# A change to a kernel

A Trainium2 kernel in raw Bass. Each change is traced through the code before it is run; then its result is given, and at the end why.

## The inputs

From the reference program:

~~~python
kernel_name = 'mk_adaln_ffn_d1_seqx_r4_92a0b3'
~~~

The reference program's inputs, by name, type and shape:

~~~text
x: float32 [2, 1024, 256]
cond_512: float32 [2, 128]
L0_cond_weight: float32 [256, 256]
L0_cond_bias: float32 [256]
L0_cond_affine_w: float32 [256, 128]
L0_cond_affine_b: float32 [256]
L0_ffn_gate_w: float32 [256, 8]
L0_ffn_sw_gate: float32 [256, 256]
L0_ffn_sw_up: float32 [256, 256]
L0_ffn_sw_down: float32 [256, 256]
L0_ffn_ew_gate: float32 [8, 256, 256]
L0_ffn_ew_up: float32 [8, 256, 256]
L0_ffn_ew_down: float32 [8, 256, 256]
~~~

## The kernel

This version passes the check below. Parts that the changes do not touch are left out, as marked.

~~~python
from contextlib import ExitStack
import concourse.bass as bass
from concourse import mybir
P = 128
F32 = mybir.dt.float32
F32R = mybir.dt.float32r
BF16 = mybir.dt.bfloat16
I32 = mybir.dt.int32
U32 = mybir.dt.uint32
ALU = mybir.AluOpType
ACT = mybir.ActivationFunctionType
AX_X = mybir.AxisListType.X
CLAMP = 256.0
STYLE_DIM = 128
GAIN = float(STYLE_DIM) ** -0.5
DEMOD_EPS = 1e-8
TOPW_EPS = 1e-20
TOP = 2
OUT_OF_RANGE = float(1 << 20)
FAR_BELOW = -3e38
def adaln_moe_ffn(nc, xT, x_rows, small, ffn_w, out, batches, n_experts):
    T, C = x_rows.shape
    KC = C // P
    F = C
    FFN_W = 2 * F + C
    E = n_experts
    NF = E + 1
    TILES = T // P
    GT = 4
# ... lines 30 to 36 stand in the diff
    BEHIND = FRONT + ROUTED
    STEPS = TILES + ROUTED
    R = 3
# ... lines 40 to 45 stand in the diff
    for name, n in (("affT", C), ("condT", batches), ("affb", KC), ("bias", KC), ("gate", KC * E), ("WT", KC * C)):
        col[name] = slice(at, at + n)
        at += n
    SMALL = at
    HEAD = col["WT"].start
    y_rows = nc.dram_tensor("y_rows", (T, C), F32).ap()
    z_rows = nc.dram_tensor("z_rows", (TOP * T, C), F32).ap()
    with ExitStack() as ctx:
        def sb(name, shape, dt=F32):
            return ctx.enter_context(nc.sbuf_tensor(name, shape, dt))
        def sem(name):
            return ctx.enter_context(nc.semaphore(name))
        def sems(name, n):
            return [sem(f"{name}{i}") for i in range(n)]
        w_hi = sb("w_hi", [P, NF, KC, FFN_W], F32R)
        w_lo = sb("w_lo", [P, NF, KC, FFN_W], F32R)
        w_raw = sb("w_raw", [P, 2, KC, FFN_W])
        base = sb("base", [P, TILES, KC, P])
# ... lines 64 to 69 left out
        z_in = w_raw[:, :, :, :].rearrange("p a k n -> p (a k n)")[:, 0:ZR * TOP * C].rearrange(
            "p (n c m) -> p n c m", n=ZR, c=TOP)
# ... lines 72 to 74 left out
        rank = sb("rank", [P, TILES, E])
        below = sb("below", [P, P], BF16)
        ones_b = sb("ones_b", [P, P], BF16)
        member = sb("member", [P, TILES + 1, E], BF16)
        escan = sb("escan", [P, 2, E // 2 + E])
        iota_row = sb("iota_row", [P, P, PAIRS], BF16)
        iota_slot = sb("iota_slot", [P, SLOTS, PAIRS], BF16)
        iota_map = sb("iota_map", [P, MAPPED])
        iota_pair = sb("iota_pair", [P, PAIRS], BF16)
        part = sb("part", [P, 1])
# ... lines 85 to 91 stand in the diff
            small_sb = ws1("small_sb", [P, SMALL])
            W_sq = ws1("W_sq", [P, KC, C])
            styles = ws1("styles", [P, KC, batches])
            styles_sq = ws1("styles_sq", [P, KC, batches])
            demod = ws1("demod", [P, KC, batches])
            dem = ws1("dem", [P, 3, KC, batches])
            x_raw = ws1("x_raw", [P, 2, KC, GT * P])
            x_mod = ws1("x_mod", [P, 2, KC, GT * P])
            y_row = ws1("y_row", [P, 2, GT, C])
        prob = sb("prob", [P, TILES, E])
        tmp = sb("tmp", [P, TILES, E])
        hit = sb("hit", [P, TOP, TILES, E])
        posh = sb("posh", [P, TOP, TILES, E])
        stat = sb("stat", [P, 5, TILES])
        e_pair = sb("e_pair", [P, TOP, TILES])
        tiles_i = sb("tiles_i", [P, E], I32)
        pos = sb("pos", [P, PAIRS])
        pos_i = sb("pos_i", [P, 3, PAIRS], I32)
        pos_lo = sb("pos_lo", [P, PAIRS], BF16)
        pos_hi = sb("pos_hi", [P, PAIRS], BF16)
        one_lo = sb("one_lo", [P, P, PAIRS], BF16)
        one_hi = sb("one_hi", [P, SLOTS, PAIRS], BF16)
        pay = sb("pay", [P, 2, SLOTS, PAIRS], BF16)
        slot_f = sb("slot_f", [P, 4, SLOTS])
        emap_c = sb("emap_c", [P, MAPPED, E])
        emap_f = sb("emap_f", [P, MAPPED])
        packs = sb("packs", [P, 2, TURNS])
        packs_i = sb("packs_i", [P, TURNS], I32)
        bank = [ctx.enter_context(nc.psum_tensor(f"bank{i}", [P, 512], F32)) for i in range(8)]
        gu = bank[0:R]
        t1_ps = bank[3][:, 0:C].rearrange("p (k m) -> p k m", k=KC)
        t2_ps = bank[4][:, 0:C].rearrange("p (k m) -> p k m", k=KC)
        z_ps = bank[5][:, 0:C]
        logit_bank = bank[6]
        logit_ps = logit_bank[:, 0:TILES * E].rearrange("p (t e) -> p t e", t=TILES)
        misc_ps = bank[7]
        style_ps = misc_ps[:, 0:KC * batches].rearrange("p (k b) -> p k b", k=KC)
        demod_ps = misc_ps[:, KC * batches:2 * KC * batches].rearrange("p (k b) -> p k b", k=KC)
        BEFORE, SLOT_AT = 16, 16 + (TILES + 1) * E
        before_ps = misc_ps[:, BEFORE:SLOT_AT].rearrange("p (t e) -> p t e", e=E)
        slot_ps = misc_ps[:, SLOT_AT:SLOT_AT + 2 * SLOTS].rearrange("p (a s) -> p a s", a=2)
        y_ps = [[bank[0], bank[1]], [bank[2], bank[3]]]
        rows_ps = [bank[4], bank[5]]
        head_in = sem("head_in")
        W_in = sem("W_in")
        xT_in = [sems("xT_in_even", KC), sems("xT_in_odd", KC)]
        w_in = sems("w_in", 2)
        base_in = sems("base_in", R)
        consts = sem("consts")
        iotas = sem("iotas")
# ... lines 142 to 149 left out
        y_biased = sem("y_biased")
        y_clipped = sem("y_clipped")
        rows_mm = sem("rows_mm")
        rows_copied = sem("rows_copied")
# ... lines 154 to 161 stand in the diff
        member_done = sem("member_done")
        before_mm = sem("before_mm")
        one_hot_done = sem("one_hot_done")
        slots_mm = sem("slots_mm")
# ... lines 166 to 188 left out
        affT, condT, affb, biasT = (small_sb[:, col[n]] for n in ("affT", "condT", "affb", "bias"))
        WT = small_sb[:, col["WT"]].rearrange("p (k o) -> p k o", k=KC)
        gate_w = small_sb[:, col["gate"]].rearrange("p (k e) -> p k e", k=KC)
        x_rows_v = x_rows.rearrange("(n p) c -> p n c", p=P)
# ... lines 193 to 198 stand in the diff
        def shared_tile(n):
            return n if n < FRONT else n - ROUTED
        def slot_tile(n):
            return n - FRONT
        def is_step(n):
            return not isinstance(n, int) or n < STEPS
        def walk(eng, iteration):
            for n in range(LOOP[0]):
                iteration(n, n % R, n // R)
            with eng.Fori(LOOP[0] // R, LOOP[1] // R) as turn:
                for j in range(R):
                    iteration(turn * R + j, j, turn)
# ... lines 211 to 219 stand in the diff
            def load_x(g):
                for k in range(KC):
# ... lines 222 to 236 stand in the diff
                if t >= ZR:
                    sp.wait_ge(fin2, t - ZR + 1)
                sp.dma_start(z_in[:, t % ZR, :, :], z_v[:, t, :, :]).then_inc(z_back[t % ZR], 16)
            def store(t):
                sp.wait_ge(fin2, t + 1)
                sp.dma_start(out_v[:, t, :], base_rows[:, t, :]).then_inc(stored, 16)
            for t in range(ZR):
                load_z(t)
            for t in range(TILES):
                store(t)
                if t + ZR < TILES:
                    load_z(t + ZR)
            sp.wait_ge(stored, 16 * TILES)
        @block.gpsimd
        def _(pool):
# ... lines 252 to 255 left out
                               base=0, pattern=[[-1, P]], channel_multiplier=1).then_inc(consts, 1)
            pool.wait_ge(W_in, 16)
            pool.tensor_tensor(W_sq[:, :, :], WT, WT, ALU.mult).then_inc(W_sq_done, 1)
            for e in range(E):
# ... lines 260 to 266 stand in the diff
            pool.iota(iota_pair[:, :], [[1, PAIRS]], base=1, channel_multiplier=0,
                      allow_small_or_imprecise_dtypes=True)
            pool.iota(part[:, :], [[0, 1]], base=0, channel_multiplier=1,
                      allow_small_or_imprecise_dtypes=True)
            pool.wait_ge(iotas, 1)
            pool.affine_select(out=below[:, :], in_=ones_b[:, :], compare_op=ALU.is_gt, fill=0.0,
                               base=0, pattern=[[1, P]], channel_multiplier=-1).then_inc(iotas, 1)
            def split_w(f):
# ... lines 275 to 288 stand in the diff
                                   f32(xT_s[:, n % R, 0, :, :]), ALU.subtract).then_inc(shared_lo_done, 1)
            def add_shared(n):
                t = shared_tile(n)
                pool.wait_ge(z_read, n + 1)
                pool.wait_ge(base_in[t % R], 16 * (t // R + 1))
                pool.tensor_tensor(base_rows[:, t, :], z_sb[:, n % R, :], base_rows[:, t, :],
                                   ALU.add).then_inc(shared_added, 1)
# ... lines 296 to 302 left out
            def scatter(n):
                pool.wait_ge(z_read, n + 1)
                r = slot_tile(n)
                pool.indirect_dma_start(z_rows, bass.IndirectOffsetOnAxis(ap=slot_s[:, r:r + 1], axis=0),
                                        z_sb[:, n % R, :], None, bounds_check=TOP * T - 1,
# ... lines 308 to 313 stand in the diff
                if n + 2 * R < BEHIND and n >= FRONT:
                    gather(n + 2 * R)
                if routed(n):
                    scatter(n)
                else:
                    add_shared(n)
                if n == 1:
                    split_w(6)
                if n == INDICES + 1:
                    pool.wait_ge(slots_done, 1)
                    for slot in range(2):
# ... lines 325 to 331 stand in the diff
                    pool.wait_ge(slots_done, 2)
        @block.scalar
# ... lines 334 to 349 stand in the diff
                    act.activation(base[:, g * GT:(g + 1) * GT, k, :],
                                   y_ps[g % 2][k][:, :].rearrange("p (t m) -> p t m", t=GT), ACT.Identity,
                                   bias=biasT[:, k:k + 1],
                                   scale=demod[:, k, batch_of(g):batch_of(g) + 1]).then_inc(y_biased, 1)
            def copy_rows(g):
                if g >= 2:
                    act.wait_ge(y_stored[g % 2], 16 * (g // 2))
                for h in range(2):
# ... lines 358 to 382 stand in the diff
                if routed(n):
                    act.wait_ge(t1_mm, slot_tile(n) + 1)
                    source = t1_ps
                else:
                    act.wait_ge(y_clipped, GROUPS)
                    source = base[:, shared_tile(n), :, :]
                if not isinstance(n, int) or n >= R:
                    act.wait_ge(gu_mm, n - R + 1)
                act.copy(xT_s[:, slot, 0, :, :], source).then_inc(xT_hi_done, 1)
            def silu(n, slot):
                act.wait_ge(gu_mm, n + 1)
                if not isinstance(n, int) or n >= R:
# ... lines 395 to 405 left out
            def read_z(n, slot, turn):
                act.wait_ge(down_mm, n + 1)
                if not isinstance(n, int) or FRONT + R <= n < BEHIND + R:
                    act.wait_ge(z_out[slot], (turn - FRONT // R) * 16)
                elif n >= R:
                    act.wait_ge(shared_added, shared_tile(n - R) + 1)
                act.copy(z_sb[:, slot, :], z_ps).then_inc(z_read, 1)
            def iteration(n, slot, turn):
                aT_hi(n)
                if is_step(n + 3):
                    xT_hi(n + 3, slot)
                if is_step(n + 2):
                    silu(n + 2, (slot + 2) % R)
# ... lines 419 to 436 stand in the diff
        @block.vector
        def _(dve):
            count = [0]
            def link(ins):
                count[0] += 1
                ins.then_inc(rt, 1)
                dve.wait_ge(rt, count[0])
            def scale_x(g):
                for k in range(KC):
                    dve.wait_ge(xT_in[g % 2][k], 16 * (g // 2 + 1))
                    if g >= 2:
                        dve.wait_ge(cond_mm, (g - 1) * KC)
                    dve.tensor_scalar(x_mod[:, g % 2, k, :], x_raw[:, g % 2, k, :],
                                      styles[:, k, batch_of(g):batch_of(g) + 1], None,
                                      ALU.mult).then_inc(x_scaled, 1)
            def clip_y(g):
                dve.wait_ge(y_biased, (g + 1) * KC)
                dve.tensor_scalar(base[:, g * GT:(g + 1) * GT, :, :], base[:, g * GT:(g + 1) * GT, :, :],
                                  CLAMP, -CLAMP, ALU.min, ALU.max).then_inc(y_clipped, 1)
            def split_w(f):
# ... lines 457 to 463 stand in the diff
                ins = dve.tensor_scalar(styles[:, k, :], style_ps[:, k, :], GAIN, affb[:, k:k + 1],
                                        ALU.mult, ALU.add)
            link(ins)
            dve.tensor_tensor(styles_sq[:, :, :], styles[:, :, :], styles[:, :, :], ALU.mult).then_inc(styles_done, 1)
            scale_x(0)
            v, root, c = (dem[:, i, :, :] for i in range(3))
            dve.wait_ge(demod_mm, 1)
            dve.tensor_scalar(v, demod_ps, DEMOD_EPS, None, ALU.add).then_inc(demod_done, 1)
            dve.wait_ge(demod_sqrt, 1)
            dve.reciprocal(demod[:, :, :], root).then_inc(demod_done, 1)
            dve.wait_ge(demod_done, 2)
            dve.tensor_tensor(c, demod[:, :, :], demod[:, :, :], ALU.mult).then_inc(demod_done, 1)
            dve.wait_ge(demod_done, 3)
            dve.scalar_tensor_tensor(out=c, in0=c, scalar=-0.5, in1=v, op0=ALU.mult, op1=ALU.mult).then_inc(demod_done, 1)
# ... lines 478 to 523 stand in the diff
                link(dve.reciprocal(rsum, rsum))
                dve.tensor_tensor(w_pair[:, :, :], e_pair[:, :, :],
                                  rsum.unsqueeze(1).broadcast_to([P, TOP, TILES]), ALU.mult).then_inc(weights_done, 1)
            def positions():
                H = E // 2
                dve.wait_ge(before_mm, 1)
                link(dve.tensor_scalar(tiles_i[:, :], before_ps[:, TILES, :], float(P - 1), None, ALU.add))
                link(dve.tensor_scalar(tiles_i[:, :], tiles_i[:, :], 7, None, ALU.logical_shift_right))
                link(dve.tensor_copy(escan[:, 0, H:], tiles_i[:, :]))
                es = 0
                for d in (1, 2, 4):
                    link(dve.tensor_tensor(escan[:, 1 - es, H:], escan[:, es, H:], escan[:, es, H - d:H + E - d], ALU.add))
                    es = 1 - es
# ... lines 537 to 546 stand in the diff
                link(dve.tensor_scalar(pos_i[:, 2, :], pos_i[:, 0, :], 7, None, ALU.logical_shift_right))
                dve.tensor_copy(pos_lo[:, :], pos_i[:, 1, :])
                link(dve.tensor_copy(pos_hi[:, :], pos_i[:, 2, :]))
                return es
            over_slots = lambda m: m.unsqueeze(1).broadcast_to([P, SLOTS, PAIRS])
            def one_hot_tiles():
                link(dve.tensor_tensor(one_hi[:, :, :], iota_slot[:, :, :], over_slots(pos_hi[:, :]), ALU.is_equal))
                dve.tensor_tensor(pay[:, 0, :, :], one_hi[:, :, :], over_slots(iota_pair[:, :]), ALU.mult).then_inc(one_hot_done, 1)
                dve.tensor_scalar(pay[:, 1, :, :], one_hi[:, :, :], part[:, 0:1], None, ALU.mult).then_inc(one_hot_done, 1)
            def one_hot_rows(a, b):
                dve.tensor_tensor(one_lo[:, a:b, :], iota_row[:, a:b, :],
                                  pos_lo[:, :].unsqueeze(1).broadcast_to([P, b - a, PAIRS]),
                                  ALU.is_equal).then_inc(one_hot_done, 1)
            def slot_indices():
                for slot in range(2):
                    dve.wait_ge(y_stored[slot], 16 * (GROUPS // 2))
                dve.wait_ge(slots_mm, 1)
                link(dve.tensor_copy(slot_f[:, 1, :], slot_ps[:, 1, :]))
                link(dve.scalar_tensor_tensor(out=slot_f[:, 0, :], in0=slot_ps[:, 0, :], scalar=float(P),
                                              in1=slot_f[:, 1, :], op0=ALU.mult, op1=ALU.add))
                link(dve.tensor_scalar(slot_f[:, 2, :], slot_f[:, 0, :], float(T + P), float(-T), ALU.is_ge, ALU.mult))
                link(dve.scalar_tensor_tensor(out=slot_f[:, 2, :], in0=slot_f[:, 0, :], scalar=float(-P),
                                              in1=slot_f[:, 2, :], op0=ALU.add, op1=ALU.add))
                dve.tensor_scalar(slot_g[:, :], slot_f[:, 2, :], 0.0, None, ALU.max).then_inc(slots_done, 1)
                link(dve.tensor_scalar(slot_f[:, 3, :], slot_f[:, 0, :], float(P), OUT_OF_RANGE, ALU.is_lt, ALU.mult))
                dve.scalar_tensor_tensor(out=slot_s[:, :], in0=slot_f[:, 0, :], scalar=float(-P),
                                         in1=slot_f[:, 3, :], op0=ALU.add, op1=ALU.add).then_inc(slots_done, 1)
            def expert_map(es):
                H = E // 2
                link(dve.tensor_tensor(emap_c[:, :, :], iota_map[:, :].unsqueeze(2).broadcast_to([P, MAPPED, E]),
                                       escan[:, es, H:].unsqueeze(1).broadcast_to([P, MAPPED, E]), ALU.is_ge))
                link(dve.tensor_reduce(emap_f[:, :], emap_c[:, :, :], AX_X, ALU.add))
                link(dve.tensor_scalar(emap_f[:, :], emap_f[:, :], float(E - 1), 1.0, ALU.min, ALU.add))
                at_step = lambda j: emap_f[:, (j // R) * R:(j // R) * R + ROUTED].rearrange(
                    "p (t r) -> p t r", r=R)[:, :, j % R]
                link(dve.scalar_tensor_tensor(out=packs[:, 0, :], in0=at_step(4), scalar=16.0, in1=at_step(3),
                                              op0=ALU.mult, op1=ALU.add))
                link(dve.scalar_tensor_tensor(out=packs[:, 1, :], in0=packs[:, 0, :], scalar=16.0, in1=at_step(2),
                                              op0=ALU.mult, op1=ALU.add))
                link(dve.scalar_tensor_tensor(out=packs[:, 0, :], in0=packs[:, 1, :], scalar=16.0, in1=at_step(1),
                                              op0=ALU.mult, op1=ALU.add))
                dve.scalar_tensor_tensor(out=packs_i[:, :], in0=packs[:, 0, :], scalar=16.0, in1=at_step(0),
                                         op0=ALU.mult, op1=ALU.add).then_inc(emap_done, 1)
            def xT_lo(n, slot):
                dve.wait_ge(xT_hi_done, n + 1)
                dve.tensor_tensor(xT_s[:, slot, 1, :, :], t1_ps, f32(xT_s[:, slot, 0, :, :]),
                                  ALU.subtract).then_inc(routed_lo_done, 1)
            def product(n, slot):
                dve.wait_ge(silu_done, n + 1)
                dve.tensor_tensor(hidden[:, 1, slot, :], gu[slot][:, F:2 * F], hidden[:, 0, slot, :],
                                  ALU.mult).then_inc(product_done, 1)
            def aT_lo(n):
                dve.wait_ge(aT_hi_done, n + 1)
                dve.tensor_tensor(aT[:, 1, :, :], t2_ps, f32(aT[:, 0, :, :]), ALU.subtract).then_inc(aT_lo_done, 1)
            def add_choices(t):
                dve.wait_ge(z_back[t % ZR], 16 * (t // ZR + 1))
                dve.wait_ge(shared_added, t + 1)
                dve.scalar_tensor_tensor(out=base_rows[:, t, :], in0=z_in[:, t % ZR, 0, :], scalar=w_pair[:, 0, t:t + 1],
                                         in1=base_rows[:, t, :], op0=ALU.mult, op1=ALU.add).then_inc(fin1, 1)
# ... lines 606 to 625 stand in the diff
                aT_lo(n)
                if is_step(n + 3) and routed(n + 3):
                    xT_lo(n + 3, slot)
                if is_step(n + 2):
# ... lines 630 to 642 stand in the diff
                add_choices(t)
        @block.tensor
        def _(pe):
            def three_pass(out_ap, s_hi, s_lo, m_hi, m_lo, first, last):
# ... lines 647 to 650 left out
            for k in range(KC):
                ins = pe.matmul(style_ps[:, k, :], affT[:, k * P:(k + 1) * P], condT, start=True, stop=True)
            ins.then_inc(style_mm, 1)
            def demod_sums():
                pe.wait_ge(W_sq_done, 1)
                pe.wait_ge(styles_done, 1)
                for o in range(KC):
                    for k in range(KC):
                        ins = pe.matmul(demod_ps[:, o, :], W_sq[:, k, o * P:(o + 1) * P], styles_sq[:, k, :],
                                        start=(k == 0), stop=(k == KC - 1))
                ins.then_inc(demod_mm, 1)
            def cond(g):
                for o in range(KC):
                    if g >= 2:
                        pe.wait_ge(y_biased, (g - 2) * KC + o + 1)
                    for k in range(KC):
                        pe.wait_ge(x_scaled, g * KC + k + 1)
                        ins = pe.matmul(y_ps[g % 2][o][:, :], WT[:, k, o * P:(o + 1) * P], x_mod[:, g % 2, k, :],
                                        start=(k == 0), stop=(k == KC - 1))
                    ins.then_inc(cond_mm, 1)
            def rows(g):
                pe.wait_ge(y_clipped, g + 1)
                for h in range(2):
                    if g >= 1:
                        pe.wait_ge(rows_copied, 2 * (g - 1) + h + 1)
                    for j in range(2):
                        for k in range(KC):
                            ins = pe.transpose(rows_ps[h][:, j * C + k * P:j * C + (k + 1) * P],
                                               base[:, g * GT + 2 * h + j, k, :], ident[:, :])
                    ins.then_inc(rows_mm, 1)
            def logits(g):
                for t in range(g * GT, (g + 1) * GT):
                    for k in range(KC):
                        ins = pe.matmul(logit_bank[:, t * E:(t + TILES) * E].rearrange("p (t e) -> p t e", t=TILES),
                                        base[:, t, k, :], gate_w[:, k, :].unsqueeze(1).broadcast_to([P, TILES, E]),
                                        start=(k == 0), stop=(k == KC - 1))
                ins.then_inc(logit_mm, 1)
            pe.wait_ge(W_in, 16)
            demod_sums()
            pe.wait_ge(consts, 2)
            cond(0)
            cond(1)
            for g in range(GROUPS):
                rows(g)
                logits(g)
                if g + 2 < GROUPS:
                    cond(g + 2)
            def t1(n, slot, turn):
                pe.wait_ge(gathered[slot], (turn - FRONT // R + 1) * 16)
                if not isinstance(n, int) or n > FRONT:
                    pe.wait_ge(routed_lo_done, slot_tile(n))
                for k in range(KC):
                    ins = pe.transpose(t1_ps[:, k, :], x_in_sb[:, slot, k * P:(k + 1) * P], ident[:, :])
                ins.then_inc(t1_mm, 1)
# ... lines 705 to 707 left out
            def unpack():
                word = pe.snap(pack)
                return [nc.s_assert_within(pe.snap((word >> (4 * j)) & 15), 1, E,
                                          skip_runtime_bounds_check_because="expert_map() bounds them to 1..E")
                        for j in range(R + 2)]
            def gate_up(n, slot, f):
# ... lines 714 to 717 left out
                if not isinstance(n, int) or n >= R:
                    pe.wait_ge(product_done, n - R + 1)
                for k in range(KC):
                    ins = three_pass(gu[slot][:, :].unsqueeze(1), xT_s[:, slot, 0, k, :], xT_s[:, slot, 1, k, :],
                                     w_hi[:, bass.ds(f, 1), k, 0:2 * F], w_lo[:, bass.ds(f, 1), k, 0:2 * F],
                                     k == 0, k == KC - 1)
                ins.then_inc(gu_mm, 1)
            def t2(n, slot):
                pe.wait_ge(product_done, n + 1)
                if not isinstance(n, int) or n >= 1:
                    pe.wait_ge(aT_lo_done, n)
                for k in range(KC):
                    ins = pe.transpose(t2_ps[:, k, :], hidden[:, 1, slot, k * P:(k + 1) * P], ident[:, :])
                ins.then_inc(t2_mm, 1)
            def down(n, f):
                pe.wait_ge(aT_lo_done, n + 1)
                if not isinstance(n, int) or n >= 1:
                    pe.wait_ge(z_read, n)
                for k in range(KC):
                    ins = three_pass(z_ps.unsqueeze(1), aT[:, 0, k, :], aT[:, 1, k, :],
                                     w_hi[:, bass.ds(f, 1), k, 2 * F:FFN_W], w_lo[:, bass.ds(f, 1), k, 2 * F:FFN_W],
# ... lines 739 to 745 stand in the diff
                    ins = pe.matmul(before_ps[:, t + 1:TILES + 1, :], ones_b[:, :],
                                    member[:, t, :].unsqueeze(1).broadcast_to([P, behind, E]),
                                    start=False, stop=(t == TILES - 1))
                ins.then_inc(before_mm, 1)
            def invert():
                pe.wait_ge(one_hot_done, 4)
                for q in range(PAIRS):
                    ins = pe.matmul(slot_ps, one_lo[:, :, q], pay[:, :, :, q],
                                    start=(q == 0), stop=(q == PAIRS - 1))
                ins.then_inc(slots_mm, 1)
            def iteration(n, slot, turn, experts):
                t2(n, slot)
                if is_step(n + 3) and routed(n + 3):
                    t1(n + 3, slot, turn + 1)
                if is_step(n + 2):
                    gate_up(n + 2, (slot + 2) % R, experts[slot + 2])
                if slot == 0 and routed(n) and (not isinstance(n, int) or n + R < FRONT + ROUTED):
                    load_pack(turn - FRONT // R + 1)
                down(n, experts[slot])
# ... lines 765 to 770 stand in the diff
            gate_up(0, 0, 0)
            gate_up(1, 1, 0)
            prefixes()
            pe.wait_ge(rows_copied, 2 * GROUPS)
            routed_from, routed_to = FRONT // R, BEHIND // R
            for n in range(FRONT - R):
                iteration(n, n % R, n // R, [0] * (R + 2))
                if n == INVERT:
                    invert()
# ... lines 780 to 786 stand in the diff
            with pe.Fori(routed_from + 1, routed_to - 1) as turn:
                experts = unpack()
                for j in range(R):
                    iteration(turn * R + j, j, turn, experts)
# ... lines 791 to 793 left out
            for turn in range(routed_to, -(-STEPS // R)):
                shared_turn(turn)
_OUT = "out_dram"
def kernel(**inputs):
# ... lines 798 to 802 left out
    B, L, C = x.shape
    E = a["L0_ffn_gate_w"].shape[1]
# ... lines 805 to 809 left out
    ffn = ffn.reshape(E + 1, C // P, P, ffn.shape[2]).transpose(0, 2, 1, 3)
    arrays = {"xT": x.reshape(4, B * L // 4, C // P, P).transpose(0, 2, 3, 1), "x_rows": x.reshape(B * L, C),
              "small": small, "ffn_w": ffn}
# ... lines 813 to 817 left out
    adaln_moe_ffn(nc, out=out, batches=B, n_experts=E, **aps)
    r = run_bass_kernel_spmd(nc, [arrays], core_ids=[0])
    return r.results[0][_OUT].reshape(B, L, C)
~~~

## The check

Each version is built for the chip and then run in the instruction-level simulator with its race detector on. The run must end, and the outputs must be finite and agree with the reference within bounds. A version can fail by a data race, a semaphore race, a deadlock, NaN or inf, wrong values, a read of memory that it has not written, or a refusal by the build. The simulator fills memory that was never written with NaN and refuses most reads of bytes that still belong to an earlier tile.

## Change 1, to the kernel above

~~~diff
--- before.py
+++ after.py
@@ -30,7 +30,7 @@
     GROUPS = TILES // GT
     PAIRS = TOP * TILES
     ROUTED = PAIRS + E - 1
-    SLOTS = 48
+    SLOTS = ROUTED + 1
     TURNS = ROUTED // 3
     MAPPED = ROUTED + 3
     FRONT = 9
@@ -40,6 +40,7 @@
     INVERT = 2
     INDICES = 3
     ZR = 6
+    POOL_SPLITS, DVE_SPLITS = (0, 2, 4, 6), (1, 3, 5, 7, 8)
     LOOP = (FRONT + R, BEHIND - R)
     assert FRONT % R == 0 and ROUTED % R == 0 and KC == 2 and GROUPS == 4 and SLOTS >= ROUTED
     at, col = 0, {}
@@ -85,7 +86,6 @@
         slot_g = sb("slot_g", [P, SLOTS], U32)
         slot_s = sb("slot_s", [P, SLOTS], U32)
         less = sb("less", [P, TILES, E])
-        picked = sb("picked", [P, TOP, TILES])
         w_pair = sb("w_pair", [P, TOP, TILES])
         with ExitStack() as stage1:
             ws1 = lambda name, shape, dt=F32: stage1.enter_context(nc.sbuf_tensor(name, shape, dt))
@@ -154,8 +154,8 @@
         y_stored = sems("y_stored", 2)
         logit_mm = sem("logit_mm")
         w_hi_done = sem("w_hi_done")
-        w_lo_even = sem("w_lo_even")
-        w_lo_odd = sem("w_lo_odd")
+        w_lo_pool = sem("w_lo_pool")
+        w_lo_dve = sem("w_lo_dve")
         rt = sem("rt")
         exp_ready = sem("exp_ready")
         exp_done = sem("exp_done")
@@ -193,6 +193,7 @@
         out_v = out.rearrange("(n p) c -> p n c", p=P)
         y_v = y_rows.rearrange("(n p) c -> p n c", p=P)
         z_v = z_rows.rearrange("(a n p) c -> p n a c", p=P, a=TOP)
+        PICKS = (slice(0, 2 * GT), slice(2 * GT, 3 * GT), slice(3 * GT, TILES))
         batch_of = lambda g: g // (GROUPS // batches)
         def routed(n):
             return not isinstance(n, int) or FRONT <= n < BEHIND
@@ -211,9 +212,9 @@
             for n in range(LOOP[1], STEPS):
                 iteration(n, n % R, n // R)
         def wait_split(eng, f):
-            eng.wait_ge(w_lo_even, f // 2 + 1)
-            if f >= 1:
-                eng.wait_ge(w_lo_odd, (f + 1) // 2)
+            eng.wait_ge(w_lo_pool, sum(i <= f for i in POOL_SPLITS))
+            if f >= DVE_SPLITS[0]:
+                eng.wait_ge(w_lo_dve, sum(i <= f for i in DVE_SPLITS))
         block = ctx.enter_context(nc.Block())
         @block.sync
         def _(sp):
@@ -222,15 +223,27 @@
                     if g >= 2:
                         sp.wait_ge(x_scaled, (g - 2) * KC + k + 1)
                     sp.dma_start(x_raw[:, g % 2, k, :], xT[g, k]).then_inc(xT_in[g % 2][k], 16)
+            def load_w(f):
+                if f >= 2:
+                    sp.wait_ge(w_hi_done, f - 1)
+                    wait_split(sp, f - 2)
+                sp.dma_start(w_raw[:, f % 2, :, :], ffn_w[f]).then_inc(w_in[f % 2], 16)
             def store_y(g):
                 sp.wait_ge(rows_copied, 2 * g + 2)
                 sp.dma_start(y_v[:, g * GT:(g + 1) * GT, :], y_row[:, g % 2, :, :]).then_inc(y_stored[g % 2], 16)
             sp.dma_start(small_sb[:, 0:HEAD], small[:, 0:HEAD]).then_inc(head_in, 16)
             sp.dma_start(small_sb[:, HEAD:SMALL], small[:, HEAD:SMALL]).then_inc(W_in, 16)
+            load_x(0)
+            load_x(1)
+            load_w(0)
+            load_w(1)
+            load_x(2)
+            load_x(3)
             for g in range(GROUPS):
-                load_x(g)
-            for g in range(GROUPS):
+                load_w(g + 2)
                 store_y(g)
+            for f in range(GROUPS + 2, NF):
+                load_w(f)
             for slot in range(R):
                 sp.wait_ge(z_out[slot], 16 * (ROUTED // R))
             def load_z(t):
@@ -260,7 +273,6 @@
                 pool.memset(rank[:, :, e:e + 1], float(E - e))
             pool.memset(ones_b[:, :], 1.0)
             pool.memset(member[:, TILES, :], 0.0)
-            pool.memset(picked[:, 0, :], 0.0)
             pool.memset(escan[:, :, :], 0.0).then_inc(iotas, 1)
             pool.iota(iota_map[:, :], [[1, MAPPED]], base=0, channel_multiplier=0,
                       allow_small_or_imprecise_dtypes=True)
@@ -275,14 +287,13 @@
                 pool.wait_ge(w_in[f % 2], 16 * (f // 2 + 1))
                 pool.wait_ge(w_hi_done, f + 1)
                 pool.tensor_tensor(w_lo[:, f, :, :], w_raw[:, f % 2, :, :], f32(w_hi[:, f, :, :]),
-                                   ALU.subtract).then_inc(w_lo_even, 1)
+                                   ALU.subtract).then_inc(w_lo_pool, 1)
             pool.iota(iota_row[:, :, :], [[1, P], [0, PAIRS]], base=0, channel_multiplier=0,
                       allow_small_or_imprecise_dtypes=True).then_inc(iotas, 1)
             split_w(0)
             pool.iota(iota_slot[:, :, :], [[1, SLOTS], [0, PAIRS]], base=0, channel_multiplier=0,
                       allow_small_or_imprecise_dtypes=True).then_inc(iotas, 1)
             split_w(2)
-            split_w(4)
             def shared_lo(n):
                 pool.wait_ge(xT_hi_done, n + 1)
                 pool.tensor_tensor(xT_s[:, n % R, 1, :, :], base[:, shared_tile(n), :, :],
@@ -308,6 +319,7 @@
                                         oob_is_err=False).then_inc(z_out[n % R], 16)
             for n in range(R):
                 shared_lo(n)
+            split_w(4)
             for n in range(STEPS):
                 if is_step(n + 3) and not routed(n + 3):
                     shared_lo(n + 3)
@@ -325,7 +337,6 @@
                         pool.wait_ge(y_stored[slot], 16 * (GROUPS // 2))
                     for m in range(FRONT, FRONT + R):
                         gather(m)
-                    split_w(8)
                 if FRONT - R <= n < FRONT:
                     gather(n + 2 * R)
                 if n == FRONT - 1:
@@ -334,16 +345,9 @@
         def _(act):
             act.wait_ge(consts, 1)
             act.activation(warm[:, :], ones[:, :], ACT.Sqrt)
-            def load_w(f):
-                if f >= 2:
-                    act.wait_ge(w_hi_done, f - 1)
-                    wait_split(act, f - 2)
-                act.dma_start(w_raw[:, f % 2, :, :], ffn_w[f]).then_inc(w_in[f % 2], 16)
             def split_w(f):
                 act.wait_ge(w_in[f % 2], 16 * (f // 2 + 1))
                 act.copy(w_hi[:, f, :, :], w_raw[:, f % 2, :, :]).then_inc(w_hi_done, 1)
-                if 1 <= f < 7:
-                    load_w(f + 1)
             def bias_y(g):
                 for k in range(KC):
                     act.wait_ge(cond_mm, g * KC + k + 1)
@@ -358,25 +362,19 @@
                     act.wait_ge(rows_mm, 2 * g + h + 1)
                     act.copy(y_row[:, g % 2, 2 * h:2 * h + 2, :],
                              rows_ps[h][:, :].rearrange("p (t c) -> p t c", t=2)).then_inc(rows_copied, 1)
-            for k in range(KC):
-                act.wait_ge(xT_in[0][k], 16)
-            load_w(0)
-            load_w(1)
             act.wait_ge(demod_done, 1)
             act.activation(dem[:, 1, :, :], dem[:, 0, :, :], ACT.Sqrt).then_inc(demod_sqrt, 1)
             act.wait_ge(demod_done, 5)
             bias_y(0)
             split_w(0)
             bias_y(1)
+            copy_rows(0)
             split_w(1)
-            copy_rows(0)
+            bias_y(2)
+            copy_rows(1)
             split_w(2)
-            bias_y(2)
             split_w(3)
-            copy_rows(1)
-            split_w(4)
             bias_y(3)
-            split_w(5)
             copy_rows(2)
             copy_rows(3)
             def xT_hi(n, slot):
@@ -419,18 +417,16 @@
                     if not routed(n + 2):
                         load_base(n + 2)
                 read_z(n, slot, turn)
-                if isinstance(n, int) and n in (0, 2, 4):
-                    split_w(6 + n // 2)
-                if isinstance(n, int) and n == 3:
-                    load_w(8)
-                if isinstance(n, int) and n == FRONT - R - 1:
-                    act.wait_ge(exp_ready, 2)
-                    act.activation(prob[:, :, :], less[:, :, :], ACT.Exp).then_inc(exp_done, 1)
-                    act.activation(e_pair[:, :, :], picked[:, :, :], ACT.Exp).then_inc(exp_done, 1)
+                if isinstance(n, int) and n in (1, 3, 4):
+                    split_w({1: 6, 3: 7, 4: 8}[n])
             for n in range(R):
                 xT_hi(n, n)
+            split_w(4)
+            act.wait_ge(exp_ready, len(PICKS))
+            act.activation(prob[:, :, :], less[:, :, :], ACT.Exp).then_inc(exp_done, 1)
             silu(0, 0)
             silu(1, 1)
+            split_w(5)
             load_base(0)
             load_base(1)
             walk(act, iteration)
@@ -457,7 +453,7 @@
                 dve.wait_ge(w_in[f % 2], 16 * (f // 2 + 1))
                 dve.wait_ge(w_hi_done, f + 1)
                 dve.tensor_tensor(w_lo[:, f, :, :], w_raw[:, f % 2, :, :], f32(w_hi[:, f, :, :]),
-                                  ALU.subtract).then_inc(w_lo_odd, 1)
+                                  ALU.subtract).then_inc(w_lo_dve, 1)
             dve.wait_ge(head_in, 16)
             dve.wait_ge(style_mm, 1)
             for k in range(KC):
@@ -478,46 +474,39 @@
             dve.wait_ge(demod_done, 4)
             dve.scalar_tensor_tensor(out=demod[:, :, :], in0=c, scalar=1.5, in1=demod[:, :, :],
                                      op0=ALU.add, op1=ALU.mult).then_inc(demod_done, 1)
-            scale_x(1)
-            clip_y(0)
-            scale_x(2)
-            clip_y(1)
-            split_w(1)
-            scale_x(3)
-            clip_y(2)
-            split_w(3)
-            clip_y(3)
-            split_w(5)
-            bc = lambda s: s.unsqueeze(2).broadcast_to([P, TILES, E])
-            mx, total, key, rsum = (stat[:, i, :] for i in range(4))
-            second = picked[:, 1, :]
-            def logits_less_max():
-                dve.wait_ge(logit_mm, GROUPS)
-                link(dve.tensor_reduce(mx, logit_ps, AX_X, ALU.max))
-                dve.tensor_tensor(less[:, :, :], logit_ps, bc(mx), ALU.subtract).then_inc(exp_ready, 1)
-                dve.wait_ge(exp_ready, 1)
-            def lowest(n):
-                h = hit[:, n, :, :]
-                link(dve.tensor_reduce(key, h, AX_X, ALU.max))
-                link(dve.tensor_tensor(h, h, bc(key), ALU.is_equal))
-            def pick_first():
-                link(dve.scalar_tensor_tensor(out=hit[:, 0, :, :], in0=less[:, :, :], scalar=0.0,
-                                              in1=rank[:, :, :], op0=ALU.is_equal, op1=ALU.mult))
-                lowest(0)
-            def pick_second():
-                link(dve.scalar_tensor_tensor(out=tmp[:, :, :], in0=hit[:, 0, :, :], scalar=FAR_BELOW,
-                                              in1=less[:, :, :], op0=ALU.mult, op1=ALU.add))
-                dve.tensor_reduce(second, tmp[:, :, :], AX_X, ALU.max).then_inc(exp_ready, 1)
-                dve.wait_ge(exp_ready, 2)
-                link(dve.tensor_tensor(hit[:, 1, :, :], tmp[:, :, :], bc(second), ALU.is_equal))
-                link(dve.tensor_tensor(hit[:, 1, :, :], hit[:, 1, :, :], rank[:, :, :], ALU.mult))
-                lowest(1)
-            def members():
-                dve.tensor_tensor(member[:, 0:TILES, :], hit[:, 0, :, :], hit[:, 1, :, :],
-                                  ALU.add).then_inc(member_done, 1)
+            def pick(tiles):
+                n = tiles.stop - tiles.start
+                bc = lambda m: m.unsqueeze(2).broadcast_to([P, n, E])
+                mx, second, key = (stat[:, i, tiles] for i in range(3))
+                first_hit, second_hit = hit[:, 0, tiles, :], hit[:, 1, tiles, :]
+                under, others, ranks = less[:, tiles, :], tmp[:, tiles, :], rank[:, tiles, :]
+                def lowest(h):
+                    link(dve.tensor_reduce(key, h, AX_X, ALU.max))
+                    link(dve.tensor_tensor(h, h, bc(key), ALU.is_equal))
+                dve.wait_ge(logit_mm, tiles.stop // GT)
+                link(dve.tensor_reduce(mx, logit_ps[:, tiles, :], AX_X, ALU.max))
+                dve.tensor_tensor(under, logit_ps[:, tiles, :], bc(mx), ALU.subtract).then_inc(exp_ready, 1)
+                dve.wait_ge(exp_ready, PICKS.index(tiles) + 1)
+                link(dve.scalar_tensor_tensor(out=first_hit, in0=under, scalar=0.0, in1=ranks,
+                                              op0=ALU.is_equal, op1=ALU.mult))
+                lowest(first_hit)
+                link(dve.scalar_tensor_tensor(out=others, in0=first_hit, scalar=FAR_BELOW, in1=under,
+                                              op0=ALU.mult, op1=ALU.add))
+                link(dve.tensor_reduce(second, others, AX_X, ALU.max))
+                link(dve.tensor_tensor(second_hit, others, bc(second), ALU.is_equal))
+                link(dve.tensor_tensor(second_hit, second_hit, ranks, ALU.mult))
+                lowest(second_hit)
+                dve.tensor_tensor(member[:, tiles, :], first_hit, second_hit, ALU.add).then_inc(member_done, 1)
+            over_pairs = lambda m: m.rearrange("p t e -> p (t e)").unsqueeze(1).broadcast_to([P, TOP, TILES * E])
+            hit_flat = hit[:, :, :, :].rearrange("p a t e -> p a (t e)")
             def pair_weights():
-                dve.wait_ge(exp_done, 2)
+                total, rsum = stat[:, 3, :], stat[:, 4, :]
+                dve.wait_ge(exp_done, 1)
                 link(dve.tensor_reduce(total, prob[:, :, :], AX_X, ALU.add))
+                link(dve.tensor_tensor(posh[:, :, :, :].rearrange("p a t e -> p a (t e)"), hit_flat,
+                                       over_pairs(prob[:, :, :]), ALU.mult))
+                link(dve.tensor_reduce(e_pair[:, :, :].rearrange("p a t -> p (a t)"),
+                                       posh[:, :, :, :].rearrange("p a t e -> p (a t) e"), AX_X, ALU.add))
                 link(dve.tensor_tensor(rsum, e_pair[:, 0, :], e_pair[:, 1, :], ALU.add))
                 link(dve.scalar_tensor_tensor(out=rsum, in0=total, scalar=TOPW_EPS, in1=rsum,
                                               op0=ALU.mult, op1=ALU.add))
@@ -537,10 +526,8 @@
                 first_tile = escan[:, es, H - 1:H + E - 1]
                 link(dve.scalar_tensor_tensor(out=tmp[:, :, :], in0=first_tile.unsqueeze(1).broadcast_to([P, TILES, E]),
                                               scalar=float(P), in1=before_ps[:, 0:TILES, :], op0=ALU.mult, op1=ALU.add))
-                link(dve.tensor_tensor(posh[:, :, :, :].rearrange("p a t e -> p a (t e)"),
-                                       hit[:, :, :, :].rearrange("p a t e -> p a (t e)"),
-                                       tmp[:, :, :].rearrange("p t e -> p (t e)").unsqueeze(1).broadcast_to([P, TOP, TILES * E]),
-                                       ALU.mult))
+                link(dve.tensor_tensor(posh[:, :, :, :].rearrange("p a t e -> p a (t e)"), hit_flat,
+                                       over_pairs(tmp[:, :, :]), ALU.mult))
                 link(dve.tensor_reduce(pos[:, :], posh[:, :, :, :].rearrange("p a t e -> p (a t) e"), AX_X, ALU.add))
                 link(dve.tensor_copy(pos_i[:, 0, :], pos[:, :]))
                 dve.tensor_scalar(pos_i[:, 1, :], pos_i[:, 0, :], P - 1, None, ALU.bitwise_and)
@@ -606,20 +593,19 @@
                 dve.wait_ge(fin1, t + 1)
                 dve.scalar_tensor_tensor(out=base_rows[:, t, :], in0=z_in[:, t % ZR, 1, :], scalar=w_pair[:, 1, t:t + 1],
                                          in1=base_rows[:, t, :], op0=ALU.mult, op1=ALU.add).then_inc(fin2, 1)
-            es_at = []
             def routing(n):
                 if n == 0:
-                    es_at.append(positions())
-                    one_hot_tiles()
-                elif n == 1:
-                    dve.wait_ge(iotas, 3)
                     one_hot_rows(0, P // 2)
                     one_hot_rows(P // 2, P)
+                elif n == 1:
+                    split_w(5)
                 elif n == INDICES:
                     slot_indices()
                 elif n == INDICES + 1:
-                    expert_map(es_at[0])
+                    expert_map(es)
                     split_w(7)
+                elif n == INDICES + 2:
+                    split_w(8)
                 elif n == FRONT - 1:
                     pair_weights()
             def iteration(n, slot, turn):
@@ -630,13 +616,23 @@
                     product(n + 2, (slot + 2) % R)
                 if isinstance(n, int) and n < FRONT:
                     routing(n)
+            scale_x(1)
+            clip_y(0)
+            scale_x(2)
+            clip_y(1)
+            scale_x(3)
+            split_w(1)
+            clip_y(2)
             dve.wait_ge(iotas, 4)
-            logits_less_max()
-            pick_first()
-            pick_second()
-            members()
+            pick(PICKS[0])
+            split_w(3)
+            clip_y(3)
+            pick(PICKS[1])
+            pick(PICKS[2])
             product(0, 0)
             product(1, 1)
+            es = positions()
+            one_hot_tiles()
             walk(dve, iteration)
             dve.wait_ge(weights_done, 1)
             for t in range(TILES):
@@ -739,7 +735,7 @@
                                      k == 0, k == KC - 1)
                 ins.then_inc(down_mm, 1)
             def prefixes():
-                pe.wait_ge(member_done, 1)
+                pe.wait_ge(member_done, len(PICKS))
                 pe.matmul(before_ps, below[:, :], member[:, :, :], start=True, stop=False)
                 for t in range(TILES):
                     behind = TILES - t
@@ -765,6 +761,8 @@
             def shared_turn(turn, ahead=None):
                 experts = [0] * R + (ahead[0:2] if ahead else [0, 0])
                 for j in range(R):
+                    if turn * R + j == FRONT - 2:
+                        wait_split(pe, NF - 1)
                     if turn * R + j < STEPS:
                         iteration(turn * R + j, j, turn, experts)
             wait_split(pe, 0)
@@ -780,7 +778,6 @@
             pe.wait_ge(emap_done, 1)
             load_pack(0)
             experts = unpack()
-            wait_split(pe, NF - 1)
             shared_turn(routed_from - 1, experts)
             for j in range(R):
                 iteration(FRONT + j, j, routed_from, experts)
~~~

### Trace

1. The diff, hunk by hunk.
- `SLOTS` 48 → `ROUTED + 1`: resizes `iota_slot`, `one_hi`, `pay`, `slot_*` and `slot_ps` in bank 7.
- `POOL_SPLITS`/`DVE_SPLITS`: new tables.
- `picked` is removed, with its memset.
- `w_lo_even/odd` become `w_lo_pool/dve`; `wait_split` is recounted.
- `PICKS`: tile slices 0:8, 8:12, 12:16.
- SP: `load_w` moves here from ACT and `load_x` is reordered; touches `w_raw`, `x_raw`, `w_in`.
- Pool: splits 0, 2, 4, 6 at new places; split 8 goes.
- ACT: new order of `split_w`, `bias_y`, `copy_rows`; one Exp into `prob` after `exp_ready` 3.
- DVE: `pick` replaces four functions; touches `stat`, `hit`, `tmp`, `less`, `member`, bank 6. `pair_weights` forms `e_pair` from `prob` and `hit` through `posh`. Splits 1, 3, 5, 7, 8, `positions` and `one_hot_tiles` move.
- PE: `prefixes` waits for `member_done` 3; `wait_split(pe, NF - 1)` moves before step 7.

2. Constants. GROUPS 4 and GT 4 give TILES 16 and PAIRS 32. Splits up to f = 8 mean NF 9, so E is 8. KC 2 gives C 256. ROUTED is 39, SLOTS 40, MAPPED 42. Bank 7 use: SLOT_AT = 16 + 17·8 = 152, ending at 232 of 512. Positions fill at most 39 tiles, so `pos_hi` is at most 38. The smaller SLOTS holds.

3. Do the split counts match their issue order? Pool issues 0, 2, 4, 6; DVE issues 1, 3, 5, then 7 in step 4 and 8 in step 5. `load_w(2)` asks pool ≥ 1. `load_w(5)` asks f-2 = 3: pool ≥ 2, dve ≥ 2. `load_w(8)` asks f-2 = 6: pool ≥ 4, dve ≥ 3. Each names the last reader of that `w_raw` half, and one engine increments each semaphore. The counts close.

4. Can the new orders lock? SP runs x0, x1, w0, w1, x2, x3, w2, y0, w3, y1, w4, y2, w5, y3, w6, w7, w8.
- `load_x(3)` needs `x_scaled` 4, from `scale_x(1)`, early on DVE.
- `load_w(3)` needs `w_hi_done` 2 and dve 1. ACT's `split_w(1)` follows `copy_rows(0)`, and DVE's `split_w(1)` follows `scale_x(3)`, which needs `cond_mm` 4. No cycle.
- DVE `split_w(3)` needs `w_hi_done` 4; ACT reaches split 3 before `bias_y(3)`, without needing `clip_y(3)`.
- Late: ACT split 7 in step 3 needs w7, hence dve 3, DVE step 1. ACT split 8 in step 4 needs pool 4, Pool step 1. PE's wait before step 7 needs dve 5, DVE step 5.
All of these advance.

5. PE's moved wait: step 7 calls `gate_up(9)` with `experts[3]`, the first routed expert, and the wait precedes it. Step 6's `gate_up(8)` uses expert 0. That covers the first dynamic use of the weights.

6. Arithmetic of `pick` and `pair_weights`. `hit` is one-hot after `lowest`; `prob` = exp(l − max); the masked sum gives 1 and exp(second). `stat` rows 0 to 2 serve the picks, 3 and 4 the sums. `posh` is reused on DVE alone, behind links. The formula agrees with the old one.

7. When does `pick(PICKS[0])` run? It waits `dve.wait_ge(logit_mm, tiles.stop // GT)`, which is 2. PE's order is rows(0), logits(0), cond(2), rows(1), logits(1), cond(3), rows(2), logits(2), rows(3), logits(3). So the count is reached before cond(3), logits(2) and logits(3), and before ACT's `bias_y(3)`. The old wait was for GROUPS, after all of those.

8. Which bytes does it write? `small_sb` and the others are entered in `with ExitStack() as stage1:`, and that block closes before `prob = sb("prob", ...)`. Exiting frees the tensors, so `prob` and what follows begin where `small_sb` began. Do the lifetimes still separate? Per partition, relative to that start:
- new tensors: `prob` 0–512, `tmp` 512–1024, `hit` 1024–2048, `posh` 2048–3072, `stat` 3072–3392;
- `small_sb` columns in the order affT 256, condT b, affb 2, bias 2, gate 16, WT 512 (b = `batches`). With b = 2: condT from 1024, bias 1040–1048, gate 1048–1112, WT 1112–3160. Another small b moves these by a few bytes only.

9. Following pick 0's writes. The first, `tensor_reduce(mx, ...)`, goes to `stat[:, 0, 0:8]`, bytes 3072–3104, inside WT, at k = 1 and output columns of the o = 1 block. PE's `cond(3)` reads `WT[:, k, o * P:(o + 1) * P]`. `cond(3)` waits for `y_biased` and `x_scaled`, neither of them after pick 0; pick 0 waits for nothing after `cond(3)`. Nothing orders this read and write.

10. `first_hit` then covers 1024–1280: condT, affb, bias, gate and the head of WT. `gate_w` is still read by `logits(2)`, and `biasT` by ACT's `bias_y(3)`, whose `cond_mm` 8 wait has no tie to the pick. Both are unordered too. `logits(3)` is worse: it follows rows(3), which waits `y_clipped` 4, and `clip_y(3)` stands after pick 0 on DVE. So gate columns already hold hits there on any schedule, and the later groups' routing would be wrong as well.

11. Bank 6: pick 0 reads `logit_ps[:, 0:8, :]` while `logits(2)` writes columns from 64 in the same bank. The columns are disjoint, but the Trainium skill's PSUM page states that a TensorE write and a VectorE access in one bank and quadrant collide even at different columns. The latest chain from DVE to `logits(2)` is `clip_y(2)` → rows(2), issued before the pick. Pick 1 against `logits(3)` has the same shape. This is a second unordered pair.

12. Remaining places. `prob` (0–512, over affT) is written after `exp_ready` 3, which follows all logits. `one_hi`, `pay` and `emap_c` over `x_mod` and `y_row` come after `before_mm`, and the first that reaches `y_row`, `emap_c`, follows `slot_indices`' `y_stored` waits. `z_in` over `w_raw` follows the scatters, which follow PE's split wait. These are ordered.

13. Weighing. Shortening the `logit_mm` wait lets picks write overlaid bytes while stage-one operands are live. The first fault expected is the data race between DVE's `stat`/`hit` writes and the PE/ACT reads of WT, gate and bias, with the bank 6 conflict beside it. The corrupted gate for `logits(3)` would give wrong values, but only at the comparison after the run. The forecast is a data race.

Verdict before the run: it fails with a data race (chance of passing: 4 in 100).

### Result

The version read memory that it had not written, or went out of bounds.

~~~text
RuntimeError: Attempt to read data for sbuf tensor small_sb (id: 32) accessed memory that's potentially conflicting with
  - hit (line 56, 
~~~

## Trying a fix

Step 10 found it: the message, cut after "line 56,", reports a read of `small_sb` (id 32) against `hit`, the overlay `first_hit` writes. Everything the early picks write there needs storage outside stage one. Step 11's bank 6 needs `logits(g)` held behind the earlier pick's reads.

~~~diff
--- before.py
+++ after.py
@@ -87,4 +87,7 @@
         slot_s = sb("slot_s", [P, SLOTS], U32)
         less = sb("less", [P, TILES, E])
+        tmp = sb("tmp", [P, TILES, E])
+        hit = sb("hit", [P, TOP, TILES, E])
+        stat = sb("stat", [P, 5, TILES])
         w_pair = sb("w_pair", [P, TOP, TILES])
         with ExitStack() as stage1:
@@ -100,8 +103,5 @@
             y_row = ws1("y_row", [P, 2, GT, C])
         prob = sb("prob", [P, TILES, E])
-        tmp = sb("tmp", [P, TILES, E])
-        hit = sb("hit", [P, TOP, TILES, E])
         posh = sb("posh", [P, TOP, TILES, E])
-        stat = sb("stat", [P, 5, TILES])
         e_pair = sb("e_pair", [P, TOP, TILES])
         tiles_i = sb("tiles_i", [P, E], I32)
@@ -676,4 +676,6 @@
                     ins.then_inc(rows_mm, 1)
             def logits(g):
+                if g >= 2:
+                    pe.wait_ge(exp_ready, g - 1)
                 for t in range(g * GT, (g + 1) * GT):
                     for k in range(KC):
~~~

The picks' scratch no longer shares bytes with `small_sb`; `posh` and later tensors are written only after all logits. The live stage-one total grows by 1856 bytes per partition, which likely fits, though left-out allocations prevent certainty. PE's new waits need pick 0 before `logits(2)` and pick 1 before `logits(3)`; each pick needs only earlier logits, so no cycle appears. A fault elsewhere in the reordered splits remains the smaller risk. Chance of passing: 85 in 100.

The patched version passed the check.

The pass confirms the patched version in the simulator; it was not run on a chip. Moving `hit` and `stat` cures the overlay. "Everything the early picks write there needs storage outside stage one" is false for `tmp`: its bytes lie over `affT`, last read before `style_mm`. The `exp_ready` waits close step 11's pair but give up the overlap of `logits(2)` and `logits(3)` with the picks' bank reads. No run tested that hunk alone.

## Why change 1 failed

The check's nearest rule is that the simulator "refuses most reads of bytes that still belong to an earlier tile"; this run shows the refusal also when the later tensor has taken the bytes. The kernel before the change had the overlay too, and `dve.wait_ge(logit_mm, GROUPS)` protected it. A chip would be harmed (not run): by the code's order, `logits(3)` would multiply by hits instead of gate weights.

The trace in hindsight. Steps 8 to 10 hold, and their offsets recount correctly. Step 13 went wrong: it ranked the fault as a data race and sent "The corrupted gate for `logits(3)`" to "wrong values, but only at the comparison after the run".

That assumed that the simulator hands over overwritten bytes. Step 10 had already shown a read after the write on every schedule, so a refusal at that read was certain if the run reached it. The cut message does not say which read of `small_sb` was refused; it may have been an earlier one that the code leaves unordered. Step 9's lead with `stat` also drew the weight to an unordered pair.

Step 11's bank 6 conflict was not reported by the failing run. The patched version orders it as well, so its pass does not show whether the check would have reported it. Step 1 also overstates the moves: Pool's splits 0, 2 and 6 and DVE's split 7 stay where they were, which does not affect the outcome.

To carry over. When a wait is shortened so that a write starts earlier, check whether the written tensor reuses bytes of a closed allocation scope whose tensor is still read later. If such a read follows the write on every schedule, forecast the simulator's refusal of that read (it refuses most of them) rather than wrong values at the comparison.
